# A change to a kernel

A Trainium2 kernel in raw Bass. Each change is traced through the code before it is run; then its result is given, and at the end why.

## The inputs

The reference program's inputs, by name, type and shape:

~~~text
x: float32 [32, 256, 512]
adj: float32 [256, 256]
L0_gnn_wq: float32 [256]
L0_gnn_wk: float32 [256]
L0_gnn_bm: float32 [256]
L1_gnn_W_lang: float32 [512, 512]
L1_gnn_W_grav: float32 [512, 512]
L1_gnn_W_V: float32 [512, 512]
L1_gnn_W_O: float32 [512, 512]
L1_gnn_gate_logit: float32 []
L1_gnn_log_sigma: float32 []
L2_gnn_bias: float32 [512]
L3_gnn_W_lang: float32 [512, 512]
L3_gnn_W_grav: float32 [512, 512]
L3_gnn_W_V: float32 [512, 512]
L3_gnn_W_O: float32 [512, 512]
L3_gnn_gate_logit: float32 []
L3_gnn_log_sigma: float32 []
~~~

## The kernel

This version passes the check below. Parts that the changes do not touch are left out, as marked.

~~~python
from contextlib import ExitStack
import concourse.bass as bass
from concourse import mybir
from concourse.alu_op_type import AluOpType as ALU
F32 = mybir.dt.float32
F32R = mybir.dt.float32r
# ... lines 7 to 17 stand in the diff
    NT = nodes // P
    FT = feats // P
    TURNS = batches // 2
    x_tiles = x.rearrange("b (t p) n -> p (b t) n", p=P)
    out_tiles = out.rearrange("b (t p) n -> p (b t) n", p=P)
    ctx = ExitStack()
    with ctx:
        def sbuf(name, shape, dtype=F32):
            return ctx.enter_context(nc.sbuf_tensor(name, shape, dtype))
        def sem(name):
            return ctx.enter_context(nc.semaphore(name))
        def sems(name):
            return [sem(f"{name}{s}") for s in range(2)]
        ident = sbuf("ident", [P, P])
        ones = sbuf("ones", [P, 1])
        adj_rhs_hi = sbuf("adj_rhs_hi", [P, NT, nodes + 2], F32R)
        adj_rhs_lo = sbuf("adj_rhs_lo", [P, NT, nodes + 2], F32R)
        adj_off = sbuf("adj_off", [P, NT, nodes])
        w2_hi = sbuf("w2_hi", [P, NT, nodes], F32R)
        w2_lo = sbuf("w2_lo", [P, NT, nodes], F32R)
        bm_col = sbuf("bm_col", [P, NT])
        bias2_row = sbuf("bias2_row", [P, U])
# ... lines 40 to 46 stand in the diff
        w_lo = [{k: sbuf(f"w{l}{k}_lo", [P, FT, U], F32R) for k in names} for l in range(2)]
        full = [sbuf(f"full{s}", [P, 8, U]) for s in range(2)]
        X = [f[:, 0:2, :] for f in full]
        CUR = [f[:, 2:4, :] for f in full]
        M = [f[:, 4:8, :] for f in full]
        XS = [sbuf(f"xs{s}", [P, 4, U], F32R) for s in range(2)]
        ZS = [sbuf(f"zs{s}", [P, 8, U], F32R) for s in range(2)]
        VS = [sbuf(f"vs{s}", [P, 4, U], F32R) for s in range(2)]
        qk = [sbuf(f"qk{s}", [P, FT, 2]) for s in range(2)]
        qmax_col = [sbuf(f"qmax_col{s}", [P, 1]) for s in range(2)]
        qmax = [sbuf(f"qmax{s}", [P, 1]) for s in range(2)]
        dq = [sbuf(f"dq{s}", [P, FT]) for s in range(2)]
        a_col = [sbuf(f"a_col{s}", [P, FT]) for s in range(2)]
        b_col = [sbuf(f"b_col{s}", [P, FT]) for s in range(2)]
        rsum = [sbuf(f"rsum{s}", [P, FT]) for s in range(2)]
# ... lines 62 to 64 left out
        veps = [sbuf(f"veps{s}", [P, NT]) for s in range(2)]
        rstd = [sbuf(f"rstd{s}", [P, NT]) for s in range(2)]
        diag = [sbuf(f"diag{s}", [P, 2, NT]) for s in range(2)]
        sq_l = [sbuf(f"sq_l{s}", [P, NT]) for s in range(2)]
        rnq = [sbuf(f"rnq{s}", [P, 2, NT]) for s in range(2)]
        gbias = [sbuf(f"gbias{s}", [P, NT]) for s in range(2)]
# ... lines 71 to 77 stand in the diff
        def cut(t, a, b, width):
# ... lines 79 to 91 stand in the diff
        KTL = [cut(t, 1, 2, nodes) for t in ZS]
        def plain(ap):
            return ap.bitcast(F32)
        def halves(row):
            return row.rearrange("p (t m) -> p t m", m=nodes)
        def squares(row):
            return row.rearrange("p (t m) -> p t m", m=P)
        x_loaded = sems("x_loaded")
        xh_ready = sems("xh_ready")
        xl_ready = sems("xl_ready")
        yt_done = sems("yt_done")
        yth_ready = sems("yth_ready")
        ytl_ready = sems("ytl_ready")
        kmat_ready = sems("kmat_ready")
        kb_done = sems("kb_done")
        dq_ready = sems("dq_ready")
        rows_ready = sems("rows_ready")
        cols_exp = sems("cols_exp")
        rows_exp = sems("rows_exp")
        btmp_ready = sems("btmp_ready")
        att_ready = sems("att_ready")
        ath_ready = sems("ath_ready")
        atl_ready = sems("atl_ready")
        att_sum = sems("att_sum")
        s_done = sems("s_done")
        agg_done = sems("agg_done")
        smat_ready = sems("smat_ready")
        rb_done = sems("rb_done")
        rrow_ready = sems("rrow_ready")
        scaled_ready = sems("scaled_ready")
# ... lines 122 to 127 stand in the diff
        ht_done = sems("ht_done")
        hth_ready = sems("hth_ready")
        htl_ready = sems("htl_ready")
        z_done = sems("z_done")
        zh_ready = sems("zh_ready")
# ... lines 133 to 136 left out
        vl_ready = sems("vl_ready")
        sq_ready = sems("sq_ready")
        rn_ready = sems("rn_ready")
        mat_ready = sems("mat_ready")
        bc_done = sems("bc_done")
# ... lines 142 to 149 stand in the diff
        ktl_ready = sems("ktl_ready")
        kv_done = sems("kv_done")
        x2h_ready = sems("x2h_ready")
        x2l_ready = sems("x2l_ready")
        l2_done = sems("l2_done")
# ... lines 155 to 175 left out
        adj_nat = half[3][:, 0, :].rearrange("p (t m) -> p t m", m=nodes)
        adj_rhs = full[1][:, 5:7, 0:nodes + 2]
        w2_full = half[3][:, 3, :].rearrange("p (t m) -> p t m", m=nodes)
# ... lines 179 to 181 left out
        def _(sp):
            sp.dma_start(adj_nat, adj.rearrange("(t p) m -> p t m", p=P)).then_inc(adj_loaded, 16)
            for c in range(NT):
                sp.dma_start(adj_rhs[:, c, nodes:nodes + 1],
                             wq[c * P:(c + 1) * P].unsqueeze(1)).then_inc(adj_loaded, 16)
                sp.dma_start(adj_rhs[:, c, nodes + 1:nodes + 2],
# ... lines 188 to 193 left out
            for l, (g, sg) in enumerate(((gate1, sigma1), (gate3, sigma3))):
# ... lines 195 to 205 left out
            def store(s, j):
                sp.wait_ge(cur_ready[s], j * 8 + 8)
                sp.dma_start(out_tiles[:, bass.ds((j * 2 + s) * NT, NT), :], CUR[s]).then_inc(stored[s], 16)
# ... lines 209 to 211 left out
            with sp.Fori(0, TURNS - 1) as i:
                for s in range(2):
                    sp.wait_ge(res_ready[s], i * 8 + 2)
# ... lines 215 to 222 left out
        def _(pe):
            mm = nc.tensor.matmul
            def product(dst, terms, late=1, wait=None):
                early = [(a[0], a[2]) for a in terms] + [(a[1], a[2]) if late else (a[0], a[3]) for a in terms]
                last = [(a[0], a[3]) if late else (a[1], a[2]) for a in terms]
                for n, (a, b) in enumerate(early):
                    mm(dst, a, b, start=(n == 0), stop=False)
                if wait:
                    pe.wait_ge(*wait)
                for n, (a, b) in enumerate(last):
                    ins = mm(dst, a, b, start=False, stop=(n == len(last) - 1))
                return ins
            def flip(dst, src):
                return mm(dst, src, ident[:], is_transpose=True, start=True, stop=True)
            pe.wait_ge(ident_ready, 1)
            pe.wait_ge(adj_loaded, 16 * 5)
            for c in range(NT):
                for o in range(NT):
                    last = flip(psum[1][:, 3, c * nodes + o * P:c * nodes + (o + 1) * P],
                                adj_nat[:, o, c * P:(c + 1) * P])
            last.then_inc(adj_t_done, 1)
            for q, (kind, l, src) in enumerate(jobs):
# ... lines 245 to 252 left out
                for t in range(FT):
                    dst = psum[q % 2][:, t, :]
                    for e in range(FT):
                        if kind == "vo":
                            last = mm(dst, src[:, e, t * P:(t + 1) * P], o_transposed[l][:, e, :],
                                      start=(e == 0), stop=(e == FT - 1))
                        else:
                            last = flip(dst[:, e * P:(e + 1) * P], src[:, e, t * P:(t + 1) * P])
# ... lines 261 to 288 stand in the diff
            def softmax_sums(s, j):
                pe.wait_ge(att_sum[s], j * 3 + 3)
                for t in range(FT):
                    last = mm(psum[s][:, 2, t:t + 1], ATT[s][3][:, t * P:(t + 1) * P], ones[:],
                              start=True, stop=True)
                last.then_inc(s_done[s], 1)
            def sum_rows(s, j):
                pe.wait_ge(smat_ready[s], j + 1)
                for t in range(FT):
                    last = flip(psum[s][:, 1, t * P:(t + 1) * P], squares(M[s][:, 3, :])[:, t, :])
                last.then_inc(rb_done[s], 1)
            def transpose_x(s, j, l):
                for n in range(NT):
                    pe.wait_ge(cur_ready[s], j * 8 + (4 * l + n + 1))
                    for d in range(FT):
                        c = (d % 2) * nodes + n * P
                        last = flip(psum[s][:, 1 + d // 2, c:c + P], CUR[s][:, n, d * P:(d + 1) * P])
                        if n == NT - 1 and d % 2:
                            last.then_inc(ht_done[s], 1)
            def project(s, j, l, kind, e):
                if kind == 0 and e == 0:
                    pe.wait_ge(hth_ready[s], j * 4 + (2 * l + 2))
                bank = (3, 0, 1, 2)[2 * kind + e // 2]
                wh, wl = w_hi[l]["lg"[kind]], w_lo[l]["lg"[kind]]
                cols = slice(e * P, (e + 1) * P)
                last = product(psum[s][:, bank, (e % 2) * nodes:(e % 2 + 1) * nodes],
                               [(wh[:, d, cols], wl[:, d, cols], HTH[s][:, d, :], HTL[s][:, d, :])
                                for d in range(FT)],
                               wait=(htl_ready[s], j * 4 + (2 * l + 2)) if kind == 0 and e == 0 else None)
                if e % 2:
                    last.then_inc(z_done[s], 1)
            def gram(s, j, l, kind, n):
# ... lines 321 to 325 left out
                hi = [(zh[:, e, cols], zh[:, e, :]) for e in range(FT)]
                lo = [p for e in range(FT) for p in ((zh[:, e, cols], zl[:, e, :]), (zl[:, e, cols], zh[:, e, :]))]
                for i, (a, b) in enumerate(hi + lo):
                    if n == 0 and i == len(hi):
                        pe.wait_ge(zl_ready[s], j * 8 + (4 * l + 2 * kind + 2))
                    last = mm(psum[s][:, (3, 1)[kind], n * nodes:(n + 1) * nodes], a, b,
                              start=(i == 0), stop=(i == 3 * FT - 1))
                if n == NT - 1:
                    last.then_inc(gram_done[s], 1)
            def values(s, j, l, n):
                cols = slice(n * P, (n + 1) * P)
                wh, wl = w_hi[l]["vo"], w_lo[l]["vo"]
                product(psum[s][:, 2 * n, :],
                        [(HTH[s][:, d, cols], HTL[s][:, d, cols], wh[:, d, :], wl[:, d, :])
                         for d in range(FT)]).then_inc(v_done[s], 1)
            def norm_rows(s, j, l):
                pe.wait_ge(mat_ready[s], j * 2 + (l + 1))
                pe.wait_ge(vl_ready[s], j * 4 + (2 * l + 1))
# ... lines 344 to 360 stand in the diff
                             for m in range(NT)],
                            late=0, wait=(ktl_ready[s], j * 2 + (l + 1)) if n == 0 else None).then_inc(kv_done[s], 1)
            def layer2(s, j):
                pe.wait_ge(x2h_ready[s], j * 2 + 2)
                for m in range(NT):
                    cols = slice(m * P, (m + 1) * P)
                    product(psum[s][:, 2 + m, :],
                            [(w2_hi[:, n, cols], w2_lo[:, n, cols], XH[s][:, n, :], XL[s][:, n, :])
                             for n in range(NT)],
                            wait=(x2l_ready[s], j * 2 + 2) if m == 0 else None).then_inc(l2_done[s], 1)
# ... lines 371 to 377 stand in the diff
            def middle_slot(s, js, l, r, jr):
                norm_rows(r, jr, 0)
                for e in range(FT):
                    project(s, js, l, 0, e)
                transpose_k(r, jr, 0)
                project(s, js, l, 1, 0)
                mix_values(r, jr, 0)
                for e in range(1, FT):
                    project(s, js, l, 1, e)
# ... lines 387 to 389 left out
                gram(s, js, l, 1, 0)
                gram(s, js, l, 1, 1)
                values(s, js, l, 0)
                transpose_x(r, jr, 1)
                values(s, js, l, 1)
# ... lines 395 to 419 stand in the diff
                    sum_rows(r, jn)
                values(s, js, l, 0)
                values(s, js, l, 1)
                if jn is not None:
                    transpose_x(r, jn, 0)
            def tail(r, j):
                norm_rows(r, j, 1)
                transpose_k(r, j, 1)
                mix_values(r, j, 1)
# ... lines 429 to 441 left out
        def _(act):
            def run(dst, src, func=ACT.Copy, **kw):
                return nc.scalar.activation(dst, src, func, **kw)
            act.wait_ge(small_loaded, 16 * 7)
            for l in range(2):
                run(gate_tmp[:, l, 0:1], gate_in[:, l, 0:1], ACT.Exp, scale=-1.0).then_inc(gate_exp, 1)
                run(inv_s2[l][:], gate_in[:, l, 1:2], ACT.Exp, scale=-2.0).then_inc(gate_exp, 1)
            for q, (kind, l, _) in enumerate(jobs):
                if kind == "o":
                    continue
                for t in range(FT):
                    act.wait_ge(prep_pe, 4 * q + t + 1)
                    run(w_hi[l][kind][:, t, :], psum[q % 2][:, t, :]).then_inc(prep_hi, 1)
            def split_x(s, j):
                act.wait_ge(x_loaded[s], j * 16 + 16)
# ... lines 457 to 483 stand in the diff
            def relu_rows(s, j):
                for o in range(NT):
                    act.wait_ge(scaled_ready[s], j * 2 + (o + 1))
                    run(M[s][:, 1 + o, :], M[s][:, 1 + o, :], ACT.Relu,
                        bias=bm_col[:, o:o + 1]).then_inc(relu_ready[s], 1)
            def split_xt(s, j, l):
                for h in range(2):
                    act.wait_ge(ht_done[s], j * 4 + (2 * l + h + 1))
                    run(XH[s][:, h, :], psum[s][:, 1 + h, :]).then_inc(hth_ready[s], 1)
            def split_z(s, j, l, kind, part):
                act.wait_ge(z_done[s], j * 8 + (4 * l + 2 * kind + part + 1))
                run(ZS[s][:, 4 * kind + part, :],
                    psum[s][:, (3, 0, 1, 2)[2 * kind + part], :]).then_inc(zh_ready[s], 1)
            def split_v(s, j, l, n):
                act.wait_ge(v_done[s], j * 4 + (2 * l + n + 1))
                run(VH[s][:, n, :], psum[s][:, 2 * n, :]).then_inc(vh_ready[s], 1)
            def sq_row(s, j, l):
                act.wait_ge(bc_done[s], j * 2 + (l + 1))
                run(M[s][:, 3, 0:nodes], psum[s][:, 0, nodes:2 * nodes]).then_inc(sqrow_ready[s], 1)
            def gauss(s, j, l):
                act.wait_ge(dist_ready[s], j * 2 + (l + 1))
                m = halves(M[s][:, 1, :])
# ... lines 506 to 517 stand in the diff
            def split_x2(s, j):
# ... lines 519 to 538 stand in the diff
            def middle_slot(s, js, l, r, jr):
# ... lines 540 to 546 stand in the diff
                split_x2(r, jr)
                split_z(s, js, l, 1, 1)
                split_v(s, js, l, 0)
# ... lines 550 to 574 stand in the diff
                split_v(s, js, l, 1)
                if jn is not None:
                    split_xt(r, jn, 0)
# ... lines 578 to 584 stand in the diff
            with act.Fori(0, TURNS - 1) as i:
                middle_slot(1, i, 0, 0, i)
                middle_slot(0, i, 1, 1, i)
                seam_slot(1, i, 1, 0, i, i + 1)
                seam_slot(0, i + 1, 0, 1, i, i + 1)
# ... lines 590 to 595 left out
        def _(dve):
            tt = nc.vector.tensor_tensor
            ts = nc.vector.tensor_scalar
            stt = nc.vector.scalar_tensor_tensor
            links = [0, 0]
            def own(s, j, ins):
                links[s] += 1
                ins.then_inc(dve_link[s], 1)
                dve.wait_ge(dve_link[s], j * DVE_LINKS + links[s])
            def low(dst, src, hi):
                return tt(dst, src, plain(hi), ALU.subtract)
            prep = [0]
            def link(ins):
                prep[0] += 1
                ins.then_inc(prep_link, 1)
                dve.wait_ge(prep_link, prep[0])
# ... lines 612 to 616 left out
            nc.vector.tensor_copy(adj_rhs[:, :, 0:nodes],
                                  psum[1][:, 3, :].rearrange("p (t m) -> p t m", m=nodes))
            nc.vector.tensor_copy(adj_off[:], adj_nat)
            link(tt(w2_full, adj_nat, adj_nat, ALU.mult))
            for t in range(NT):
                blk = slice(t * P, (t + 1) * P)
                tt(w2_full[:, t, blk], w2_full[:, t, blk], ident[:], ALU.add)
                link(tt(scratch[t], adj_nat[:, t, blk], ident[:], ALU.mult))
                link(tt(adj_off[:, t, blk], adj_nat[:, t, blk], scratch[t], ALU.subtract))
            nc.vector.tensor_copy(adj_rhs_hi[:], adj_rhs)
            link(nc.vector.tensor_copy(w2_hi[:], w2_full))
            low(adj_rhs_lo[:], adj_rhs, adj_rhs_hi[:])
            low(w2_lo[:], w2_full, w2_hi[:]).then_inc(adj_prep, 1)
# ... lines 630 to 639 stand in the diff
                    src = psum[q % 2][:, t, :]
                    if kind == "o":
                        dve.wait_ge(prep_pe, 4 * q + t + 1)
                        nc.vector.tensor_copy(o_transposed[l][:, t, :], src).then_inc(prep_out, 1)
                    else:
                        hi += 1
                        dve.wait_ge(prep_hi, hi)
                        low(w_lo[l][kind][:, t, :], src, w_hi[l][kind][:, t, :]).then_inc(prep_out, 1)
            def norm_stats(s, j, layer):
                for n in range(NT):
                    dve.wait_ge(res_ready[s], j * 8 + (2 * layer + n + 1))
                    ins = nc.vector.bn_stats(stats[s][:, n, :], CUR[s][:, n, :])
                ins.then_inc(stats_ready[s], 1)
                dve.wait_ge(stats_ready[s], j * 4 + (layer + 1))
# ... lines 654 to 660 stand in the diff
                for n in range(NT):
                    ins = ts(CUR[s][:, n, :], CUR[s][:, n, :], mv[s][:, n, 0:1], rstd[s][:, n:n + 1],
# ... lines 663 to 670 stand in the diff
                nc.vector.tensor_copy(squares(M[s][:, 2, :]), qk[s][:, :, 1:2].to_broadcast([P, FT, P]))
                nc.vector.tensor_copy(M[s][:, 3, 0:P],
                                      qmax_col[s][:].to_broadcast([P, P])).then_inc(kmat_ready[s], 1)
            def softmax_args(s, j):
# ... lines 675 to 694 stand in the diff
                nc.vector.tensor_copy(squares(M[s][:, 3, :]),
                                      rsum[s][:].unsqueeze(2).to_broadcast([P, FT, P])).then_inc(smat_ready[s], 1)
            def scale_agg(s, j):
                dve.wait_ge(rrow_ready[s], j + 1)
                for o, bank in enumerate((3, 0)):
                    dve.wait_ge(agg_done[s], j * 2 + (o + 1))
                    tt(M[s][:, 1 + o, :], psum[s][:, bank, :], M[s][:, 0, :],
                       ALU.mult).then_inc(scaled_ready[s], 1)
            def add_x(s, j):
                for o in range(NT):
                    dve.wait_ge(relu_ready[s], j * 2 + (o + 1))
                    ins = tt(CUR[s][:, o, :], M[s][:, 1 + o, :], X[s][:, o, :], ALU.add)
                    ins.then_inc(res_ready[s], 1)
            def split_xt(s, j, l):
                for h in range(2):
                    dve.wait_ge(hth_ready[s], j * 4 + (2 * l + h + 1))
                    low(XL[s][:, h, :], psum[s][:, 1 + h, :], XH[s][:, h, :]).then_inc(htl_ready[s], 1)
            def split_z(s, j, l, kind, part):
                dve.wait_ge(zh_ready[s], j * 8 + (4 * l + 2 * kind + part + 1))
                low(ZS[s][:, 4 * kind + 2 + part, :], psum[s][:, (3, 0, 1, 2)[2 * kind + part], :],
                    ZS[s][:, 4 * kind + part, :]).then_inc(zl_ready[s], 1)
            def split_v(s, j, l, n):
                dve.wait_ge(vh_ready[s], j * 4 + (2 * l + n + 1))
                low(VL[s][:, n, :], psum[s][:, 2 * n, :], VH[s][:, n, :]).then_inc(vl_ready[s], 1)
            def cosine_start(s, j, l):
                dve.wait_ge(gram_done[s], j * 4 + (2 * l + 1))
                for n in range(NT):
                    nc.vector.tensor_tensor_reduce(
                        squares(M[s][:, 2, :])[:, n, :], psum[s][:, 3, n * (nodes + P):n * (nodes + P) + P], ident[:],
                        1.0, 0.0, ALU.mult, ALU.add, diag[s][:, 0, n:n + 1])
                own(s, j, stt(halves(M[s][:, 0, :]), halves(psum[s][:, 3, :]), 0.0, adj_off[:],
                              ALU.max, ALU.mult))
                ts(sq_l[s][:], diag[s][:, 0, :], EPS_KERNEL ** 2, None, ALU.max)
            def gauss_start(s, j, l):
                dve.wait_ge(gram_done[s], j * 4 + (2 * l + 2))
                for n in range(NT):
                    ins = nc.vector.tensor_tensor_reduce(
                        squares(M[s][:, 2, :])[:, 2 + n, :], psum[s][:, 1, n * (nodes + P):n * (nodes + P) + P], ident[:],
                        1.0, 0.0, ALU.mult, ALU.add, diag[s][:, 1, n:n + 1])
                own(s, j, ins)
                own(s, j, ts(rnq[s][:, 1, :], diag[s][:, 1, :], -0.5, None, ALU.mult))
                ts(gbias[s][:], rnq[s][:, 1, :], inv_s2[l][:], None, ALU.mult).then_inc(sq_ready[s], 1)
            def norm_squares(s, j, l):
                dve.wait_ge(rn_ready[s], j * 2 + (l + 1))
                nc.vector.tensor_copy(
                    squares(M[s][:, 2, :]),
                    rnq[s][:].rearrange("p a b -> p (a b)").unsqueeze(2).to_broadcast([P, 4, P])
                ).then_inc(mat_ready[s], 1)
            def kernel_rows(s, j, l):
                dve.wait_ge(sqrow_ready[s], j * 2 + (l + 1))
                tt(halves(M[s][:, 1, :]), halves(psum[s][:, 1, :]),
                   M[s][:, 3:4, 0:nodes].to_broadcast([P, NT, nodes]), ALU.add).then_inc(dist_ready[s], 1)
                m = halves(M[s][:, 0, :])
                for n in range(NT):
# ... lines 749 to 770 stand in the diff
                low(ZS[s][:, 1, :], psum[s][:, 3, :], ZS[s][:, 0, :]).then_inc(ktl_ready[s], 1)
# ... lines 772 to 778 stand in the diff
                    low(XL[s][:, n, :], CUR[s][:, n, :], XH[s][:, n, :]).then_inc(x2l_ready[s], 1)
            def add_bias2(s, j):
                for m in range(NT):
                    dve.wait_ge(l2_done[s], j * 2 + (m + 1))
                    tt(CUR[s][:, m, :], psum[s][:, 2 + m, :], bias2_row[:], ALU.add).then_inc(res_ready[s], 1)
# ... lines 784 to 790 stand in the diff
                norm_stats(s, j, 0)
                normalise(s, j, 0)
# ... lines 793 to 799 stand in the diff
                split_kt(r, jr, 0)
                add_kv(r, jr, 0)
                norm_stats(r, jr, 1)
                split_z(s, js, l, 1, 0)
                normalise(r, jr, 1)
# ... lines 805 to 810 left out
                gauss_start(s, js, l)
                split_v(s, js, l, 0)
                norm_squares(s, js, l)
                split_xt(r, jr, 1)
                split_v(s, js, l, 1)
# ... lines 816 to 841 stand in the diff
                    scale_agg(r, jn)
                    add_x(r, jn)
                    norm_stats(r, jn, 0)
                gauss_start(s, js, l)
                split_v(s, js, l, 0)
                if jn is not None:
                    normalise(r, jn, 0)
                norm_squares(s, js, l)
# ... lines 850 to 861 stand in the diff
                norm_stats(r, j, 3)
                normalise(r, j, 3)
            first_layer(0, 0)
            seam_slot(0, 0, 0, 1, None, 0)
            with dve.Fori(0, TURNS - 1) as i:
# ... lines 867 to 876 left out
        def _(pool):
# ... lines 878 to 881 left out
            def split_x(s, j):
                pool.wait_ge(xh_ready[s], j + 1)
                nc.gpsimd.tensor_tensor(XL[s], X[s], plain(XH[s]), ALU.subtract).then_inc(xl_ready[s], 1)
            def add_att(s, j):
                for t in range(1, FT):
                    pool.wait_ge(atl_ready[s], j * 4 + (t + 1))
                    if t > 1:
                        pool.wait_ge(att_sum[s], j * 3 + (t - 1))
                    nc.gpsimd.tensor_tensor(ATT[s][t], ATT[s][t - 1], ATT[s][t], ALU.add).then_inc(att_sum[s], 1)
            def inverse_std(s, j, layer):
                pool.wait_ge(var_ready[s], j * 4 + (layer + 1))
# ... lines 893 to 901 left out
            def seam_slot(s, js, l, r, jr, jn):
                if jn is not None:
                    split_x(r, jn)
                if jr is not None:
                    inverse_std(r, jr, 3)
                if jn is not None:
# ... lines 908 to 910 left out
            split_x(0, 0)
# ... lines 912 to 929 left out
def kernel(**inputs):
# ... lines 931 to 942 left out
    for i, (shape, dtype) in enumerate(_OUTS):
# ... lines 944 to 948 left out
~~~

## The check

Each version is built for the chip and then run in the instruction-level simulator with its race detector on. The run must end, and the outputs must be finite and agree with the reference within bounds. A version can fail by a data race, a semaphore race, a deadlock, NaN or inf, wrong values, a read of memory that it has not written, or a refusal by the build. The simulator fills memory that was never written with NaN and refuses most reads of bytes that still belong to an earlier tile. The race detector takes semaphore waits and drains, with what follows from them, as order. Queue order serves between TensorE's matmuls and transposes, except in the row-tile case below; on another engine it does not order a compute instruction's write after an earlier compute instruction's read, whatever the distance. It also counts as data races, when nothing orders them, two engines on one PSUM bank and 32-partition quadrant, reads included; two matmuls from different row tiles of one tiling mode into one bank and quadrant; and two Pool instructions in which different Q7 cores both read or both write the same 16 partitions, the cores being counted from each operand's start partition. A wait on an engine's compute instruction covers its earlier compute instructions. Most reads of SBUF or PSUM bytes last written under another tensor's name are refused, padding included.

## Change 1, to the kernel above

~~~diff
--- before.py
+++ after.py
@@ -7,11 +7,12 @@
 ACT = mybir.ActivationFunctionType
 AX = mybir.AxisListType
 P = 128
+TILE_ORDER = (2, 0, 1, 3)
 U = 512
 EPS_LN = 1e-5
 EPS_KERNEL = 1e-8
 SLOPE = 0.01
-DVE_LINKS = 22
+DVE_LINKS = 20
 def gnn_stack(nc, x, adj, wq, wk, bm, w1l, w1g, w1v, w1o, gate1, sigma1, bias2,
               w3l, w3g, w3v, w3o, gate3, sigma3, out):
     batches, nodes, feats = x.shape
@@ -40,7 +41,7 @@
         minus_half = sbuf("minus_half", [P, NT])
         gate_in = sbuf("gate_in", [P, 2, 2])
         gate_tmp = sbuf("gate_tmp", [P, 2, 2])
-        mix = [sbuf(f"mix{l}", [P, 2, NT]) for l in range(2)]
+        mix = [sbuf(f"mix{l}", [P, 2]) for l in range(2)]
         inv_s2 = [sbuf(f"inv_s2{l}", [P, 1]) for l in range(2)]
         names = ("l", "g", "vo")
         w_hi = [{k: sbuf(f"w{l}{k}_hi", [P, FT, U], F32R) for k in names} for l in range(2)]
@@ -71,7 +72,7 @@
         deg = [sbuf(f"deg{s}", [P, 2, NT]) for s in range(2)]
         degm = [sbuf(f"degm{s}", [P, 2, NT]) for s in range(2)]
         rdeg = [sbuf(f"rdeg{s}", [P, 2, NT]) for s in range(2)]
-        coef = [sbuf(f"coef{s}", [P, 2, NT]) for s in range(2)]
+        coef = [sbuf(f"coef{s}", [P, NT]) for s in range(2)]
         psum = [ctx.enter_context(nc.psum_tensor(f"psum{s}", [P, 4, U], F32)) for s in range(2)]
         XH = [t[:, 0:2, :] for t in XS]
         XL = [t[:, 2:4, :] for t in XS]
@@ -79,13 +80,13 @@
             return t[:, a:b, :].rearrange("p a (c w) -> p (a c) w", w=width)
         HTH = [cut(t, 0, 2, nodes) for t in XS]
         HTL = [cut(t, 2, 4, nodes) for t in XS]
-        YTH = [cut(t, 0, 2, nodes) for t in VS]
-        YTL = [cut(t, 2, 4, nodes) for t in VS]
+        YTH = [cut(t, 2, 4, nodes) for t in ZS]
+        YTL = [cut(t, 4, 6, nodes) for t in ZS]
         VH = [t[:, 0:2, :] for t in VS]
         VL = [t[:, 2:4, :] for t in VS]
         ATT = [[f[:, u, :] for u in (6, 7, 2, 3)] for f in full]
-        ATH = [t[:, 0:4, :] for t in ZS]
-        ATL = [t[:, 4:8, :] for t in ZS]
+        ATH = [[t[:, u, :] for u in range(4)] for t in VS]
+        ATL = [[t[:, u, :] for u in (0, 1, 6, 7)] for t in ZS]
         ZH = [[cut(t, 4 * k, 4 * k + 2, nodes) for k in range(2)] for t in ZS]
         ZL = [[cut(t, 4 * k + 2, 4 * k + 4, nodes) for k in range(2)] for t in ZS]
         KTH = [cut(t, 0, 1, nodes) for t in ZS]
@@ -122,6 +123,7 @@
         relu_ready = sems("relu_ready")
         res_ready = sems("res_ready")
         stats_ready = sems("stats_ready")
+        mean_ready = sems("mean_ready")
         var_ready = sems("var_ready")
         rstd_ready = sems("rstd_ready")
         cur_ready = sems("cur_ready")
@@ -142,8 +144,6 @@
         sqrow_ready = sems("sqrow_ready")
         dist_ready = sems("dist_ready")
         gauss_ready = sems("gauss_ready")
-        coef_ready = sems("coef_ready")
-        ag_ready = sems("ag_ready")
         k_ready = sems("k_ready")
         kt_done = sems("kt_done")
         kth_ready = sems("kth_ready")
@@ -261,28 +261,30 @@
                     last.then_inc(prep_pe, 1)
             def adj_x(s, j):
                 pe.wait_ge(xh_ready[s], j + 1)
-                pe.wait_ge(res_ready[s], j * 8)
-                for t in range(FT):
+                pe.wait_ge(k_ready[s], j * 2)
+                for t in TILE_ORDER:
                     cols = slice(t * P, (t + 1) * P)
                     product(psum[s][:, t, 0:nodes + 2],
                             [(XH[s][:, c, cols], XL[s][:, c, cols], adj_rhs_hi[:, c, :], adj_rhs_lo[:, c, :])
                              for c in range(NT)],
-                            late=0, wait=(xl_ready[s], j + 1) if t == 0 else None).then_inc(yt_done[s], 1)
+                            late=0, wait=(xl_ready[s], j + 1) if t == TILE_ORDER[0] else None).then_inc(yt_done[s], 1)
             def k_rows(s, j):
                 pe.wait_ge(kmat_ready[s], j + 1)
                 for t in range(FT):
-                    flip(psum[s][:, 0, t * P:(t + 1) * P], squares(M[s][:, 2, :])[:, t, :])
+                    flip(psum[s][:, 2, t * P:(t + 1) * P], squares(M[s][:, 2, :])[:, t, :])
                 flip(psum[s][:, 1, 0:P], M[s][:, 3, 0:P]).then_inc(kb_done[s], 1)
-            def aggregate(s, j):
-                for t in range(FT):
+            def aggregate(s, j, tiles):
+                if 0 in tiles:
+                    pe.wait_ge(res_ready[s], j * 8)
+                for t in tiles:
                     pe.wait_ge(ath_ready[s], j * 4 + (t + 1))
                     for o, bank in enumerate((3, 0)):
                         for y in (YTH, YTL):
-                            mm(psum[s][:, bank, :], y[s][:, t, o * P:(o + 1) * P], ATH[s][:, t, :],
+                            mm(psum[s][:, bank, :], y[s][:, t, o * P:(o + 1) * P], ATH[s][t],
                                start=(t == 0 and y is YTH), stop=False)
                     pe.wait_ge(atl_ready[s], j * 4 + (t + 1))
                     for o, bank in enumerate((3, 0)):
-                        last = mm(psum[s][:, bank, :], YTH[s][:, t, o * P:(o + 1) * P], ATL[s][:, t, :],
+                        last = mm(psum[s][:, bank, :], YTH[s][:, t, o * P:(o + 1) * P], ATL[s][t],
                                   start=False, stop=(t == FT - 1))
                         if t == FT - 1:
                             last.then_inc(agg_done[s], 1)
@@ -344,17 +346,21 @@
                 for t in range(4):
                     last = flip(psum[s][:, 0, t * P:(t + 1) * P], squares(M[s][:, 2, :])[:, t, :])
                 last.then_inc(bc_done[s], 1)
-            def transpose_k(s, j, l):
+            def transpose_k(s, j, l, lo_next=None):
                 pe.wait_ge(k_ready[s], j * 2 + (l + 1))
+                if l == 1 and lo_next is not None:
+                    pe.wait_ge(kmat_ready[s], lo_next + 1)
                 for m in range(NT):
                     for n in range(NT):
                         last = flip(psum[s][:, 3, m * nodes + n * P:m * nodes + (n + 1) * P],
                                     halves(M[s][:, 0, :])[:, n, m * P:(m + 1) * P])
                 last.then_inc(kt_done[s], 1)
-            def mix_values(s, j, l):
+            def mix_values(s, j, l, lo_next=None):
                 pe.wait_ge(kth_ready[s], j * 2 + (l + 1))
                 pe.wait_ge(vl_ready[s], j * 4 + (2 * l + 2))
                 for n in range(NT):
+                    if n == 1 and lo_next is not None:
+                        pe.wait_ge(dq_ready[s], lo_next + 1)
                     cols = slice(n * P, (n + 1) * P)
                     product(psum[s][:, n, :],
                             [(KTH[s][:, m, cols], KTL[s][:, m, cols], VH[s][:, m, :], VL[s][:, m, :])
@@ -371,7 +377,7 @@
             def first_layer(s, j):
                 adj_x(s, j)
                 k_rows(s, j)
-                aggregate(s, j)
+                aggregate(s, j, (0, 1, 2, 3))
                 softmax_sums(s, j)
                 sum_rows(s, j)
                 transpose_x(s, j, 0)
@@ -395,25 +401,29 @@
             def seam_slot(s, js, l, r, jr, jn):
                 if jr is not None:
                     norm_rows(r, jr, 1)
-                for e in range(FT):
+                for e in range(3):
                     project(s, js, l, 0, e)
-                if jr is not None:
-                    transpose_k(r, jr, 1)
+                if jn is not None:
+                    adj_x(r, jn)
+                project(s, js, l, 0, 3)
+                if jr is not None:
+                    transpose_k(r, jr, 1, jn)
+                if jn is not None:
+                    k_rows(r, jn)
                 project(s, js, l, 1, 0)
                 if jr is not None:
-                    mix_values(r, jr, 1)
-                if jn is not None:
-                    adj_x(r, jn)
+                    mix_values(r, jr, 1, jn)
                 project(s, js, l, 1, 1)
+                if jn is not None:
+                    aggregate(r, jn, (0, 1))
                 project(s, js, l, 1, 2)
-                if jn is not None:
-                    k_rows(r, jn)
                 project(s, js, l, 1, 3)
                 gram(s, js, l, 0, 0)
                 gram(s, js, l, 0, 1)
+                if jn is not None:
+                    aggregate(r, jn, (2, 3))
                 gram(s, js, l, 1, 0)
                 if jn is not None:
-                    aggregate(r, jn)
                     softmax_sums(r, jn)
                 gram(s, js, l, 1, 1)
                 if jn is not None:
@@ -457,27 +467,29 @@
                 act.wait_ge(v_done[s], j * 4)
                 run(XH[s], X[s]).then_inc(xh_ready[s], 1)
             def split_adj_x(s, j):
-                act.wait_ge(kv_done[s], j * 4)
-                for t in range(FT):
-                    act.wait_ge(yt_done[s], j * 4 + (t + 1))
+                for n, t in enumerate(TILE_ORDER):
+                    act.wait_ge(yt_done[s], j * 4 + (n + 1))
                     run(YTH[s][:, t, :], psum[s][:, t, 0:nodes]).then_inc(yth_ready[s], 1)
             def softmax_factors(s, j):
                 act.wait_ge(dq_ready[s], j + 1)
                 run(a_col[s][:], dq[s][:], ACT.Exp)
                 run(b_col[s][:], dq[s][:], ACT.Exp, scale=SLOPE).then_inc(cols_exp[s], 1)
-                act.wait_ge(rows_ready[s], j + 1)
-                run(M[s][:, 1, :], M[s][:, 1, :], ACT.Exp, scale=SLOPE - 1.0)
+                act.wait_ge(rows_ready[s], j * 2 + 1)
+                run(M[s][:, 1, :], M[s][:, 1, :], ACT.Exp, scale=SLOPE - 1.0).then_inc(rows_exp[s], 1)
+                act.wait_ge(rows_ready[s], j * 2 + 2)
                 run(M[s][:, 0, :], M[s][:, 0, :], ACT.Exp, scale=1.0 - SLOPE).then_inc(rows_exp[s], 1)
             def low_slope(s, j, t):
                 if t == 0:
                     act.wait_ge(cols_exp[s], j + 1)
-                    act.wait_ge(rows_exp[s], j + 1)
+                    act.wait_ge(rows_exp[s], j * 2 + 1)
                 if t == 2:
                     act.wait_ge(stored[s], j * 16)
                 run(ATT[s][t], M[s][:, 1, :], scale=b_col[s][:, t:t + 1]).then_inc(btmp_ready[s], 1)
             def split_att(s, j, t):
+                if t == 0:
+                    act.wait_ge(kv_done[s], j * 4)
                 act.wait_ge(att_ready[s], j * 4 + (t + 1))
-                run(ATH[s][:, t, :], ATT[s][t]).then_inc(ath_ready[s], 1)
+                run(ATH[s][t], ATT[s][t]).then_inc(ath_ready[s], 1)
             def sum_row(s, j):
                 act.wait_ge(rb_done[s], j + 1)
                 run(M[s][:, 0, :], psum[s][:, 1, :]).then_inc(rrow_ready[s], 1)
@@ -506,12 +518,6 @@
                 for n in range(NT):
                     last = run(m[:, n, :], m[:, n, :], ACT.Exp, scale=inv_s2[l][:], bias=gbias[s][:, n:n + 1])
                 last.then_inc(gauss_ready[s], 1)
-            def weigh_gauss(s, j, l):
-                act.wait_ge(coef_ready[s], j * 2 + (l + 1))
-                m = halves(M[s][:, 1, :])
-                for n in range(NT):
-                    last = run(m[:, n, :], m[:, n, :], scale=coef[s][:, 1, n:n + 1])
-                last.then_inc(ag_ready[s], 1)
             def split_kt(s, j, l):
                 act.wait_ge(kt_done[s], j * 2 + (l + 1))
                 run(ZS[s][:, 0, :], psum[s][:, 3, :]).then_inc(kth_ready[s], 1)
@@ -519,20 +525,17 @@
                 for n in range(NT):
                     act.wait_ge(cur_ready[s], j * 8 + (2 + n + 1))
                     run(XH[s][:, n, :], CUR[s][:, n, :]).then_inc(x2h_ready[s], 1)
-            def attention(s, j):
-                low_slope(s, j, 0)
-                low_slope(s, j, 1)
-                split_att(s, j, 0)
-                low_slope(s, j, 2)
-                split_att(s, j, 1)
-                low_slope(s, j, 3)
-                split_att(s, j, 2)
-                split_att(s, j, 3)
+            def attention(s, j, t):
+                low_slope(s, j, t)
+                low_slope(s, j, t + 1)
+                split_att(s, j, t)
+                split_att(s, j, t + 1)
             def first_layer(s, j):
                 split_x(s, j)
                 split_adj_x(s, j)
                 softmax_factors(s, j)
-                attention(s, j)
+                attention(s, j, 0)
+                attention(s, j, 2)
                 sum_row(s, j)
                 relu_rows(s, j)
                 split_xt(s, j, 0)
@@ -540,7 +543,6 @@
                 sq_row(r, jr, 0)
                 gauss(r, jr, 0)
                 split_z(s, js, l, 0, 0)
-                weigh_gauss(r, jr, 0)
                 split_z(s, js, l, 0, 1)
                 split_kt(r, jr, 0)
                 split_z(s, js, l, 1, 0)
@@ -550,25 +552,24 @@
                 split_xt(r, jr, 1)
                 split_v(s, js, l, 1)
             def seam_slot(s, js, l, r, jr, jn):
+                if jn is not None:
+                    split_x(r, jn)
                 if jr is not None:
                     sq_row(r, jr, 1)
                     gauss(r, jr, 1)
                 split_z(s, js, l, 0, 0)
-                if jr is not None:
-                    weigh_gauss(r, jr, 1)
-                if jn is not None:
-                    split_x(r, jn)
+                if jn is not None:
+                    split_adj_x(r, jn)
                 split_z(s, js, l, 0, 1)
                 if jr is not None:
                     split_kt(r, jr, 1)
                 if jn is not None:
-                    split_adj_x(r, jn)
+                    softmax_factors(r, jn)
+                    attention(r, jn, 0)
                 split_z(s, js, l, 1, 0)
-                if jn is not None:
-                    softmax_factors(r, jn)
                 split_z(s, js, l, 1, 1)
                 if jn is not None:
-                    attention(r, jn)
+                    attention(r, jn, 2)
                     sum_row(r, jn)
                     relu_rows(r, jn)
                 split_v(s, js, l, 0)
@@ -578,7 +579,6 @@
             def tail(r, j):
                 sq_row(r, j, 1)
                 gauss(r, j, 1)
-                weigh_gauss(r, j, 1)
                 split_kt(r, j, 1)
             first_layer(0, 0)
             seam_slot(0, 0, 0, 1, None, 0)
@@ -630,10 +630,8 @@
             dve.wait_ge(gate_exp, 4)
             for l in range(2):
                 link(ts(gate_tmp[:, l, 1:2], gate_tmp[:, l, 0:1], 1.0, None, ALU.add))
-                link(nc.vector.reciprocal(mix[l][:, 0, 0:1], gate_tmp[:, l, 1:2]))
-                nc.vector.tensor_copy(mix[l][:, 0, 1:2], mix[l][:, 0, 0:1])
-                for n in range(NT):
-                    link(ts(mix[l][:, 1, n:n + 1], mix[l][:, 0, 0:1], -1.0, 1.0, ALU.mult, ALU.add))
+                link(nc.vector.reciprocal(mix[l][:, 0:1], gate_tmp[:, l, 1:2]))
+                link(ts(mix[l][:, 1:2], mix[l][:, 0:1], -1.0, 1.0, ALU.mult, ALU.add))
             hi = 0
             for q, (kind, l, _) in enumerate(jobs):
                 for t in range(FT):
@@ -654,7 +652,8 @@
                 nc.vector.tensor_copy(count[s][:], stats[s][:, 0, 0:1])
                 for n in range(NT):
                     ins = nc.vector.bn_aggr(mv[s][:, n, :], stats[s][:, n, :])
-                own(s, j, ins)
+                ins.then_inc(mean_ready[s], 1)
+                dve.wait_ge(mean_ready[s], j * 4 + (layer + 1))
                 ts(veps[s][:], mv[s][:, :, 1], EPS_LN, None, ALU.add).then_inc(var_ready[s], 1)
             def normalise(s, j, layer):
                 dve.wait_ge(rstd_ready[s], j * 4 + (layer + 1))
@@ -663,8 +662,8 @@
                              ALU.subtract, ALU.mult)
                     ins.then_inc(cur_ready[s], 1)
             def split_adj_x(s, j):
-                for t in range(FT):
-                    dve.wait_ge(yth_ready[s], j * 4 + (t + 1))
+                for n, t in enumerate(TILE_ORDER):
+                    dve.wait_ge(yth_ready[s], j * 4 + (n + 1))
                     low(YTL[s][:, t, :], psum[s][:, t, 0:nodes], YTH[s][:, t, :]).then_inc(ytl_ready[s], 1)
                 own(s, j, nc.vector.tensor_copy(qk[s][:], psum[s][:, :, nodes:nodes + 2]))
                 own(s, j, nc.vector.reduce_max(qmax_col[s][:], qk[s][:, :, 0], AX.X))
@@ -675,20 +674,18 @@
                 dve.wait_ge(kb_done[s], j + 1)
                 own(s, j, nc.vector.reduce_max(qmax[s][:], psum[s][:, 1, 0:P], AX.X))
                 ts(dq[s][:], qk[s][:, :, 0], qmax[s][:], None, ALU.subtract).then_inc(dq_ready[s], 1)
-                ts(M[s][:, 1, :], psum[s][:, 0, :], qmax[s][:], 0.0, ALU.add, ALU.max)
-                ts(M[s][:, 0, :], psum[s][:, 0, :], qmax[s][:], 0.0, ALU.add,
+                ts(M[s][:, 1, :], psum[s][:, 2, :], qmax[s][:], 0.0, ALU.add,
+                   ALU.max).then_inc(rows_ready[s], 1)
+                ts(M[s][:, 0, :], psum[s][:, 2, :], qmax[s][:], 0.0, ALU.add,
                    ALU.min).then_inc(rows_ready[s], 1)
-            def attention(s, j):
-                for t in range(FT):
-                    dve.wait_ge(btmp_ready[s], j * 4 + (t + 1))
-                    stt(ATT[s][t], M[s][:, 0, :], a_col[s][:, t:t + 1], ATT[s][t],
-                        ALU.mult, ALU.max).then_inc(att_ready[s], 1)
-                    if t:
-                        split_att(s, j, t - 1)
-                split_att(s, j, FT - 1)
+            def attention(s, j, t):
+                dve.wait_ge(rows_exp[s], j * 2 + 2)
+                dve.wait_ge(btmp_ready[s], j * 4 + (t + 1))
+                stt(ATT[s][t], M[s][:, 0, :], a_col[s][:, t:t + 1], ATT[s][t],
+                    ALU.mult, ALU.max).then_inc(att_ready[s], 1)
             def split_att(s, j, t):
                 dve.wait_ge(ath_ready[s], j * 4 + (t + 1))
-                low(ATL[s][:, t, :], ATT[s][t], ATH[s][:, t, :]).then_inc(atl_ready[s], 1)
+                low(ATL[s][t], ATT[s][t], ATH[s][t]).then_inc(atl_ready[s], 1)
             def sum_squares(s, j):
                 dve.wait_ge(s_done[s], j + 1)
                 own(s, j, nc.vector.reciprocal(rsum[s][:], psum[s][:, 2, 0:FT]))
@@ -749,22 +746,20 @@
                     ins = stt(m[:, n, :], psum[s][:, 0, 0:nodes], rnq[s][:, 0, n:n + 1], m[:, n, :],
                               ALU.mult, ALU.mult, accum_out=deg[s][:, 0, n:n + 1])
                 own(s, j, ins)
-            def kernel_weights(s, j, l):
+            def kernel_mix(s, j, l):
                 dve.wait_ge(gauss_ready[s], j * 2 + (l + 1))
-                g = halves(M[s][:, 1, :])
+                m, g = halves(M[s][:, 0, :]), halves(M[s][:, 1, :])
                 for n in range(NT):
                     ins = stt(g[:, n, :], g[:, n, :], 1.0, adj_off[:, n, :], ALU.min, ALU.mult,
                               accum_out=deg[s][:, 1, n:n + 1])
                 own(s, j, ins)
-                own(s, j, ts(degm[s][:], deg[s][:], EPS_KERNEL, None, ALU.max))
+                ts(degm[s][:], deg[s][:], EPS_KERNEL, None, ALU.max)
+                own(s, j, ts(g, g, mix[l][:, 1:2], None, ALU.mult))
                 own(s, j, nc.vector.reciprocal(rdeg[s][:], degm[s][:]))
-                tt(coef[s][:], rdeg[s][:], mix[l][:], ALU.mult).then_inc(coef_ready[s], 1)
-            def kernel_mix(s, j, l):
-                dve.wait_ge(coef_ready[s], j * 2 + (l + 1))
-                dve.wait_ge(ag_ready[s], j * 2 + (l + 1))
-                m, g = halves(M[s][:, 0, :]), halves(M[s][:, 1, :])
-                for n in range(NT):
-                    ins = stt(m[:, n, :], m[:, n, :], coef[s][:, 0, n:n + 1], g[:, n, :], ALU.mult, ALU.add)
+                own(s, j, stt(coef[s][:], rdeg[s][:, 0, :], mix[l][:, 0:1], degm[s][:, 1, :],
+                              ALU.mult, ALU.mult))
+                for n in range(NT):
+                    ins = stt(m[:, n, :], m[:, n, :], coef[s][:, n:n + 1], g[:, n, :], ALU.mult, ALU.add)
                 ins.then_inc(k_ready[s], 1)
             def split_kt(s, j, l):
                 dve.wait_ge(kth_ready[s], j * 2 + (l + 1))
@@ -772,7 +767,8 @@
             def add_kv(s, j, l):
                 for n in range(NT):
                     dve.wait_ge(kv_done[s], j * 4 + (2 * l + n + 1))
-                    tt(CUR[s][:, n, :], psum[s][:, n, :], CUR[s][:, n, :], ALU.add).then_inc(res_ready[s], 1)
+                    stt(CUR[s][:, n, :], psum[s][:, n, :], rdeg[s][:, 1, n:n + 1], CUR[s][:, n, :],
+                        ALU.mult, ALU.add).then_inc(res_ready[s], 1)
             def split_x2(s, j):
                 for n in range(NT):
                     dve.wait_ge(x2h_ready[s], j * 2 + (n + 1))
@@ -784,7 +780,9 @@
             def first_layer(s, j):
                 split_adj_x(s, j)
                 softmax_args(s, j)
-                attention(s, j)
+                for t in range(FT):
+                    attention(s, j, t)
+                    split_att(s, j, t)
                 sum_squares(s, j)
                 scale_agg(s, j)
                 add_x(s, j)
@@ -793,7 +791,6 @@
                 split_xt(s, j, 0)
             def middle_slot(s, js, l, r, jr):
                 kernel_rows(r, jr, 0)
-                kernel_weights(r, jr, 0)
                 split_z(s, js, l, 0, 0)
                 kernel_mix(r, jr, 0)
                 split_z(s, js, l, 0, 1)
@@ -816,26 +813,36 @@
             def seam_slot(s, js, l, r, jr, jn):
                 if jr is not None:
                     kernel_rows(r, jr, 1)
-                    kernel_weights(r, jr, 1)
                 split_z(s, js, l, 0, 0)
                 if jr is not None:
                     kernel_mix(r, jr, 1)
+                if jn is not None:
+                    end_batch_links(r)
+                    split_adj_x(r, jn)
                 split_z(s, js, l, 0, 1)
                 if jr is not None:
                     split_kt(r, jr, 1)
+                if jn is not None:
+                    softmax_args(r, jn)
+                    attention(r, jn, 0)
+                    attention(r, jn, 1)
+                if jr is not None:
                     add_kv(r, jr, 1)
+                if jn is not None:
+                    split_att(r, jn, 0)
+                if jr is not None:
                     norm_stats(r, jr, 3)
-                    end_batch(r, jr)
-                if jn is not None:
-                    split_adj_x(r, jn)
+                if jn is not None:
+                    split_att(r, jn, 1)
                 if jr is not None:
                     normalise(r, jr, 3)
                 split_z(s, js, l, 1, 0)
-                if jn is not None:
-                    softmax_args(r, jn)
                 split_z(s, js, l, 1, 1)
                 if jn is not None:
-                    attention(r, jn)
+                    attention(r, jn, 2)
+                    attention(r, jn, 3)
+                    split_att(r, jn, 2)
+                    split_att(r, jn, 3)
                 cosine_start(s, js, l)
                 if jn is not None:
                     sum_squares(r, jn)
@@ -850,12 +857,11 @@
                 split_v(s, js, l, 1)
                 if jn is not None:
                     split_xt(r, jn, 0)
-            def end_batch(s, j):
+            def end_batch_links(s):
                 assert links[s] in (0, DVE_LINKS), links
                 links[s] = 0
             def tail(r, j):
                 kernel_rows(r, j, 1)
-                kernel_weights(r, j, 1)
                 kernel_mix(r, j, 1)
                 split_kt(r, j, 1)
                 add_kv(r, j, 1)
~~~

### Trace

1. Hunks in order.
- Constants: `TILE_ORDER = (2, 0, 1, 3)`; `DVE_LINKS` goes from 22 to 20.
- `mix` becomes [P,2] and `coef` becomes [P,NT].
- YTH moves to ZS rows 2:4, YTL to ZS 4:6, ATH to VS 0..3, ATL to ZS 0,1,6,7.
- `mean_ready` is added; `coef_ready` and `ag_ready` go.
- PE: `adj_x` waits `k_ready`; `k_rows` uses bank 2; `aggregate` is split; `transpose_k` and `mix_values` gain waits; the seam is reordered.
- ACT: `split_x` and `split_adj_x` move up, the `kv_done` wait moves, `rows_exp` counts two per batch, `weigh_gauss` goes.
- DVE: prep mix, `norm_stats`, rows in bank 2, attention in pieces, `kernel_mix`, a scaled `add_kv`, the seam, the link reset.

2. Does 20 links match? `split_adj_x` 2, `softmax_args` 1, `sum_squares` 1, `cosine_start` 1x2, `gauss_start` 2x2, `kernel_rows` 1x2, `kernel_mix` 4x2: 20. Stream 0 enters the loop with 4+3=7, then 12, 15, 20 at `end_batch_links(0)`, 0, 4, and 7 at loop end. Stream 1 enters with 4, then 7, 12, 15, 20, 0, 4. Both match their entry values. Later `norm_stats(r, jr, 3)` uses `mean_ready`, so no old-batch link follows the reset.

3. Arithmetic. Old K = m·rdeg0·mix0 + g·rdeg1·mix1. New K = m·(rdeg0·mix0·degm1) + g·mix1, and `add_kv` multiplies by `rdeg[s][:, 1, n:n + 1]`. The output row is K's row, so the factor is on the right index. degm1 is at least 1e-8, so nothing divides by zero. `deg` is accumulated before g is scaled.
RAW on degm: its `ts` has no link, but `own(ts(g...))` next waits on a later DVE instruction, which covers it. rdeg, coef and g are each linked before use. `rdeg` is next rewritten only after later links.

4. PSUM of stream r at the seam. `adj_x` writes bank 2 first, after `k_ready >= jn*2`. Can V in bank 2 still be read? The DVE `split_v(...,1)` precedes `kernel_mix` in DVE order, and its `vh_ready` wait covers ACT. Banks 0 and 1 are read by `kernel_rows`, bank 3 by `cosine_start`, all before that `k_ready`. ACT's bank 0 read feeds `sqrow_ready`. All four are free.

5. Next writers. `transpose_k` fills bank 3 after `kmat_ready >= jn+1`, which follows YTH, YTL and the qk copy. `k_rows` puts banks 2 and 1 behind the same wait. `mix_values` n=0 writes bank 0, whose tile is already read; n=1 writes bank 1 after `dq_ready`, which follows the linked `reduce_max`. DVE may still read bank 2 then, a different bank. `aggregate` writes 3 and 0 after `res_ready >= jn*8`, behind both `add_kv` and the DVE `split_kt`, itself behind ACT's. `softmax_sums` on bank 2 comes through `att_sum`, Pool and `atl_ready`, after the row reads.

6. Accumulation across the aggregate split: between tiles (0,1) and (2,3) PE writes only psum[s]. The Trainium skill's PSUM page says a start matmul clears bits over its own bank and quadrants, so psum[r] banks 3 and 0 keep theirs. Start occurs at t=0 YTH only, and `agg_done` rises only at t=3: two per batch.

7. Is M row 0 overwritten while K is being transposed? `softmax_args` waits `kb_done`, raised by `k_rows`, which PE issues after `transpose_k`. Matmuls complete in order by the TensorE page, so it is covered. M row 1: g was read by the last `stt`s of `kernel_mix`; the two `own` waits of `split_adj_x` lie between. M rows 2 and 3: PE's flips ended before `sqrow_ready`, and the DVE broadcast read before its links. `low_slope` writes ATT[0], ATT[1] (M 2,3) after `cols_exp`, itself after `dq_ready` and so `kb_done`.

8. ZS and VS. YTH and YTL overwrite rows 2:6 of the old Z; their last readers are the grams of the prior slot, earlier in PE order than `yt_done`. KT uses rows 0 and 1, disjoint. ATL 0,1 overwrite KT: DVE waits `ath_ready`, and ACT's t=0 waited `kv_done >= jn*4`, the end of `mix_values`. ATH overwrites V behind that same wait. ATL 6,7 are old ZL, read by finished grams.
`aggregate` reads YTL before any `atl_ready` wait; `k_rows`' `kmat_ready` covers it. Later Z and V writes wait on `z_done` and `v_done`, issued after all aggregates.

9. X. The early `split_x` still waits `x_loaded` and `v_done >= jn*4`, the last XH/XL readers; Pool follows `xh_ready`. Loads depend on `add_x` of the previous batch, long past. The rest of the SP loop is left out.

10. Counters. `rows_exp` is 2j+1 for M[1], which `low_slope` waits for, and 2j+2 for M[0], which DVE `attention` waits for. `rows_ready` likewise. `TILE_ORDER` is shared by PE, ACT and DVE, so count n+1 names the same tile. `mean_ready` follows the `stats_ready` numbering; the layer 2 call is in left-out lines.

11. Deadlock in the seam. PE: three projects, `adj_x`, project 3, `transpose_k`, `k_rows`, project, `mix_values`. ACT `split_z(0,0)` needs project 1; `gauss` is earlier, so DVE reaches `kernel_mix` and `adj_x` runs. ACT and DVE take YT, so `kmat_ready` rises; `transpose_k`, `split_kt`, `k_rows`, `dq_ready` follow. `mix_values` needs `ktl_ready`, which DVE raises before `softmax_args`, and `dq_ready`, which needs only `kb_done`. ACT `split_att(0)` then has `kv_done` and att 1; att 2 comes from DVE before `add_kv`. `aggregate(0,1)` needs atl 2, reached before `normalise`, and `res_ready`. Projects (1,2) and (1,3) then feed `split_z(1,1)`. `low_slope` t=2 waits `stored`, fed by `normalise(r, jr, 3)`, whose rstd comes from Pool before its attention sums. `aggregate(2,3)`, sums and `cosine_start` close without a cycle.

12. First trip, jr None: `links[1]` is 0, `k_ready >= 0`. psum[1] was last used by prep; the `htl_ready` wait in project(0,..,0,0), earlier on PE, covers DVE prep reads. First `adj_x(0,0)` on psum[0] depends on left-out prep waits.

13. Legality: `add_kv` has one PSUM input, a [P,1] scalar and one SBUF input; ATH and ATL stay F32R [P,512]. In-place `ts(g, g, ...)` overlaps exactly. Pool `add_att` t=1 waits atl 2, after both splits.

14. Weighing: no fault was followed to a failure. The riskiest access is `adj_x` writing r's banks before K's transpose and mix; `pe.wait_ge(k_ready[s], j * 2)` together with the `kmat_ready` and `dq_ready` waits closes it. The forecast is that the version passes; the residual risk lies in left-out lines.

Verdict before the run: it passes the check (chance of passing: 84 in 100).

### Result

The version passed the check.

## Why change 1 passed

A near version failed with a data race:

~~~text
PsumBankConflict: PSUM bank conflict (core 0): PE WRITE(psum0) and the earlier DVE READ(psum0) both use PSUM bank 1, partitions 0-31, and nothing orders them: the earlier instruction is DVE instruction #277 and engine PE is only synchronized with DVE instructions through #276.
Prior Instruction I-3493 : DVE TensorReduce wait:S[kb_done0]>=R[DVE_tmp_3490] out=[dt.float32@qmax0_set:[[1, 128], [1, 1]]] in=[dt.float32@psum0_set+512:[[2048, 128], [1, 128]]] op=AluOpType.max axis=AxisListType.X  update:S[dve_link0]++1
[cut]
~~~

From that version to this one:

~~~diff
--- before.py
+++ after.py
@@ -356,8 +356,10 @@
                                     halves(M[s][:, 0, :])[:, n, m * P:(m + 1) * P])
                 last.then_inc(kt_done[s], 1)
-            def mix_values(s, j, l):
+            def mix_values(s, j, l, lo_next=None):
                 pe.wait_ge(kth_ready[s], j * 2 + (l + 1))
                 pe.wait_ge(vl_ready[s], j * 4 + (2 * l + 2))
                 for n in range(NT):
+                    if n == 1 and lo_next is not None:
+                        pe.wait_ge(dq_ready[s], lo_next + 1)
                     cols = slice(n * P, (n + 1) * P)
                     product(psum[s][:, n, :],
@@ -411,5 +413,5 @@
                 project(s, js, l, 1, 0)
                 if jr is not None:
-                    mix_values(r, jr, 1)
+                    mix_values(r, jr, 1, jn)
                 project(s, js, l, 1, 1)
                 if jn is not None:
~~~

The tight place is PSUM bank 1 of stream r at the seam. `k_rows` puts the row of column maxima there (`flip(psum[s][:, 1, 0:P], ...)`). DVE reads it in `softmax_args` with `reduce_max(qmax[s][:], psum[s][:, 1, 0:P], AX.X)`. PE then reaches `mix_values(r, jr, 1, jn)`, whose n=1 product overwrites `psum[s][:, 1, :]`.

The older waits do not cover that read. `ktl_ready` is raised by `split_kt`, which DVE issues just before `softmax_args`. `kth_ready` and `vl_ready` concern earlier work too. The added `pe.wait_ge(dq_ready[s], lo_next + 1)` does cover it: `dq_ready` is raised by the `ts` after the linked `reduce_max`.

The near version lacks that wait and does not pass `jn`. Its message names a PE write against DVE TensorReduce #277, which waits on `kb_done0` and writes `qmax0`, in bank 1, with PE synchronized only through #276. Instruction #276 is likely the `split_kt` subtraction. The message does not print the PE instruction; it is likely the first n=1 matmul.

The wait makes no cycle, since `k_rows` precedes `mix_values` on PE. The later row reads use bank 2, which `mix_values` does not write. The deciding rule, one bank and quadrant touched by two unordered engines, comes from the message and the stated check; the Trainium skill's PSUM page describes it as a hardware error.

The trace in hindsight. The forecast was right. Step 5 decided it: "n=1 writes bank 1 after `dq_ready`, which follows the linked `reduce_max`" is the pair in the near version's message. Step 11 shows that this wait needs only `kb_done` and closes no cycle, and step 14 lists it among the closing lines. The recount of 20 links and the entry values 7 and 4 hold.

Step 9 leaves part of the SP loop open, step 10 the layer 2 call, step 11 relies on partly unprinted Pool order, and step 12 on left-out prep waits. The pass settles these doubts for the simulator only; the chip was not run.

To carry over. When the next batch's work is moved ahead of the previous batch's last matmuls in the same PSUM banks, list for each bank the last reader on another engine, and check that the PE wait names a semaphore raised at or after that read, not one raised just before it.
